# A change to a kernel

A Trainium2 kernel in Tile for eight cores. Each change is traced through the code before it is run; then its result is given, and at the end why.

## The inputs

From the reference program:

~~~python
kernel_name = 'mk_adj_resnorm_d2_adj_r2_3a7ebd'
_drawn_inputs = setup_float32
def setup_float32(seed: int=0):
    np.random.seed(seed)
    _w = jnp.asarray
    def _rec_inputs():
        import jax
        import jax.numpy as jnp
        _gk = jax.random.key(0)
        x = 7.22e-05 + 1 * jax.random.normal(jax.random.fold_in(_gk, 1), (16, 512, 128), jnp.float32)
        _a = jax.random.bernoulli(jax.random.fold_in(_gk, 2), 0.03125, (512, 512))
        _a = jnp.logical_or(_a, jnp.swapaxes(_a, -1, -2))
        _a = jnp.logical_or(_a, jnp.eye(512, dtype=bool))
        _af = _a.astype(jnp.float32)
        _af = _af * jax.random.uniform(jax.random.fold_in(_gk, 3), (512, 512), jnp.float32, 0.05, 0.000976562)
        adj = _af
        return (x, adj)
    x, adj = _rec_inputs()
    def _L0_gnn_setup():
        import jax, jax.numpy as jnp
        import numpy as np
        N_STEPS = 8
        SPATIAL_SCALE = 1.0
        key = jax.random.key(0)
        ks = jax.random.split(key, 6)
        B, N, D = (32, 512, 128)
        x = jax.random.normal(ks[0], (B, N, D), dtype=jnp.float32)
        adj_mx = jax.random.uniform(ks[1], (N, N), dtype=jnp.float32) / N
        alpha_train = jnp.ones((N,), dtype=jnp.float32)
        w = jnp.eye(D, dtype=jnp.float32) + 0.01 * jax.random.normal(ks[2], (D, D), dtype=jnp.float32)
        d = jax.random.uniform(ks[3], (D,), dtype=jnp.float32)
        fc_in_w = jax.random.normal(ks[4], (D, D), dtype=jnp.float32) * (1.0 / np.sqrt(D))
        fc_in_b = jnp.zeros((D,), dtype=jnp.float32)
        return {'x': x, 'adj_mx': adj_mx, 'alpha_train': alpha_train, 'w': w, 'd': d, 'fc_in_w': fc_in_w, 'fc_in_b': fc_in_b, 'vt': 0}
    _L0_gnn_all = _L0_gnn_setup()
    _L0_gnn_in = {k: v for k, v in _L0_gnn_all.items() if k in ('alpha_train', 'w', 'd', 'fc_in_w', 'fc_in_b')}
    del _L0_gnn_all
    def _L1_gnn_setup():
        import jax, jax.numpy as jnp
        import numpy as np
        B, N, IN_DIM, OUT_DIM, H = (2, 2048, 128, 128, 4)
        HEAD_DIM = OUT_DIM // H
        EDGE_P = 0.01
        key = jax.random.key(0)
        k1, k2, k3 = jax.random.split(key, 3)
        h = jax.random.normal(k1, (B, N, IN_DIM), dtype=jnp.float32)
        W = jax.random.normal(k2, (IN_DIM, 3 * OUT_DIM), dtype=jnp.float32) / np.sqrt(IN_DIM)
        adj = (jax.random.uniform(k3, (N, N)) < EDGE_P).astype(jnp.float32)
        adj = jnp.maximum(adj, jnp.eye(N, dtype=jnp.float32))
        return {'h': h, 'W': W, 'adj': adj}
    _L1_gnn_all = _L1_gnn_setup()
    _L1_gnn_in = {k: v for k, v in _L1_gnn_all.items() if k in ('W',)}
    del _L1_gnn_all
    return {'x': x, 'adj': adj, 'L0_gnn_alpha_train': _L0_gnn_in['alpha_train'], 'L0_gnn_w': _L0_gnn_in['w'], 'L0_gnn_d': _L0_gnn_in['d'], 'L0_gnn_fc_in_w': _L0_gnn_in['fc_in_w'], 'L0_gnn_fc_in_b': _L0_gnn_in['fc_in_b'], 'L1_gnn_W': _L1_gnn_in['W']}
def setup_float32(seed=0):
    import zlib
    import numpy as np
    out = dict(_drawn_inputs(seed))
    spreads = {'L0_gnn_alpha_train': (1.0, 0.2), 'L0_gnn_fc_in_b': (0.0, 0.1)}
    factors = {}
    for name, (base, spread) in spreads.items():
        noise = np.random.default_rng([zlib.crc32(name.encode()), seed]).standard_normal(out[name].shape)
        drawn = base * np.exp(spread * noise) if base else spread * noise
        out[name] = jnp.asarray(drawn.astype(out[name].dtype))
    for name, factor in factors.items():
        out[name] = (out[name] * factor).astype(out[name].dtype)
    return out
def setup_inputs():
    return {k: jnp.asarray(v).astype(jnp.bfloat16) for k, v in setup_float32(0).items()}
~~~

## The kernel

This version passes the check below.

~~~python
from math import comb
import concourse.bass as bass
from concourse import mybir
from concourse.masks import make_identity
AF = mybir.ActivationFunctionType
ALU = mybir.AluOpType
ET = mybir.EngineType
BF = mybir.dt.bfloat16
F32 = mybir.dt.float32
U16 = mybir.dt.uint16
STEPS = 8
DT = 1.0 / STEPS
GROUP = [list(range(8))]
def input_shard_spec():
    return {"x": (("core_a", "core_b", "hbm"), None, None)}
PIECES = ((0, (0, 1)), (0, (2, 3)), (1, (0, 1)), (1, (2,)), (1, (3,)))
WARM = 8
BIAS = {}
class Buf:
    def __init__(self, kind, early=0):
        self.kind, self.early, self.users, self.slot, self.tile = kind, early, [], None, None
class Op:
    def __init__(self, eng, dur, fn, deps, order, bufs, lag):
        self.eng, self.dur, self.fn, self.lag = eng, dur, fn, lag
        self.deps = [d for d in deps if d is not None]
        self.order = [d for d in order if d is not None]
        self.bufs = bufs
        self.tag = self.neg = None
        for b in bufs:
            if b.users and b.users[0] not in self.deps:
                self.order.append(b.users[0])
            b.users.append(self)
        self.start = self.end = None
        self.prio = 0.0
class Plan:
    LOOK = 0.6
    SAME = {"A": 140, "V": 60, "G": 60}
    HOP = {"P": 200, "A": 150, "V": 150, "G": 150, "D": 600}
    def __init__(self):
        self.ops, self.tag = [], "init"
    def __call__(self, eng, dur, fn, deps=(), order=(), bufs=(), lag=0):
        o = Op(eng, dur if isinstance(dur, dict) else {eng: dur}, fn, deps, order, list(bufs), lag)
        o.tag = self.tag
        self.ops.append(o)
        return o
    def ready(self, d, eng):
        if d.chosen == eng:
            return d.end + d.lag + self.SAME.get(eng, 0)
        return d.end + d.lag + self.HOP.get(d.chosen, 0)
    def rank(self, bias=None):
        succ = {}
        for o in self.ops:
            for d in o.deps:
                succ.setdefault(id(d), []).append((o, 170 + d.lag))
            for d in o.order:
                succ.setdefault(id(d), []).append((o, 0))
        for o in reversed(self.ops):
            o.path = min(o.dur.values()) + max([n.path + h for n, h in succ.get(id(o), [])], default=0.0)
            o.prio = o.path + (bias or {}).get(o.tag, 0.0)
        return succ
    def schedule(self, slots, bias=None):
        succ = self.rank(bias)
        wait = {}
        cand = {e: [] for e in "PAVGDS"}
        def enter(o):
            for e in o.dur:
                r = max([self.ready(d, e) for d in o.deps] + [d.start for d in o.order], default=0.0)
                cand[e].append((-o.prio, o.seq, r, o))
                cand[e].sort(key=lambda c: c[:2])
        for i, o in enumerate(self.ops):
            o.seq, o.start, o.end = i, None, None
            for b in o.bufs:
                b.slot = b.tile = None
                b.left = len(b.users)
                b.until = 0.0
        for o in self.ops:
            wait[id(o)] = sum(d.end is None for d in o.deps) + sum(d.start is None for d in o.order)
            if not wait[id(o)]:
                enter(o)
        done, t = [], 0.0
        free = {"P": 1650.0, "A": 1400.0, "V": 300.0, "G": 3500.0, "D": 0.0, "S": 4000.0}
        avail = {k: 0.0 for k in slots if k[0] == "M" or len(k) == 3}
        def pick(b):
            if b.slot is not None:
                return b.slot
            if b.kind == "S":
                names = ["S0", "S1", "S2"]
            else:
                names = (["M0", "M1"], ["M0", "M1", "S2a", "S2b"], ["M0", "M1", "S2a", "S2b", "S1a", "S1b", "S0a", "S0b"])[b.early]
            for k in names:
                if all(avail[q] is not None and avail[q] <= t for q in ([k + "a", k + "b"] if b.kind == "S" else [k])):
                    return k
            return None
        def parts(b):
            return [b.slot + "a", b.slot + "b"] if b.kind == "S" else [b.slot]
        while len(done) < len(self.ops):
            issued = False
            for e in "PAVGDS":
                if free[e] > t:
                    continue
                hold = None
                for c in cand[e]:
                    o, r = c[3], c[2]
                    if r > t:
                        if len(o.dur) == 1 and (hold is None or r < hold):
                            hold = r
                        continue
                    if hold is not None and hold < t + self.LOOK * o.dur[e]:
                        continue
                    if len(o.dur) > 1 and any(x != e and free[x] <= t and o.dur[x] < o.dur[e] for x in o.dur):
                        continue
                    got = [pick(b) for b in o.bufs]
                    if any(g is None for g in got):
                        continue
                    for b, g in zip(o.bufs, got):
                        b.slot = g
                        for q in parts(b):
                            avail[q] = None
                    o.start, o.chosen = t, e
                    o.end = free[e] = t + o.dur[e] * (1.6 if e == "P" and t < 5000 else 1.0)
                    done.append(o)
                    for x in o.dur:
                        cand[x] = [k for k in cand[x] if k[3] is not o]
                    for n, _ in succ.get(id(o), []):
                        wait[id(n)] -= 1
                        if not wait[id(n)]:
                            enter(n)
                    for b in o.bufs:
                        b.left -= 1
                        b.until = max(b.until, o.end)
                        if not b.left:
                            for q in parts(b):
                                avail[q] = b.until + 100
                    issued = True
                    break
            if not issued:
                nxt = [f for f in free.values() if f > t] + [v for v in avail.values() if v is not None and v > t]
                nxt += [c[2] for l in cand.values() for c in l if c[2] > t]
                assert nxt, "no schedule"
                t = min(nxt)
        return done
def pe(n, cols):
    return n * max(27, cols * 0.513 + 2)
def vp(n):
    return 65 + 1.04 * n
def vs(n):
    return 65 + 0.52 * n
def ap(n):
    return 51 + n / 1.2
def kernel(tc, ins, outs):
    nc = tc.nc
    x, adj = ins["x"], ins["adj"]
    alpha, w, d = ins["L0_gnn_alpha_train"], ins["L0_gnn_w"], ins["L0_gnn_d"]
    fcw, fcb, W = ins["L0_gnn_fc_in_w"], ins["L0_gnn_fc_in_b"], ins["L1_gnn_W"]
    out = outs[0]
    with (
        tc.sbuf_pool(name="sb", bufs=1) as sb,
        tc.psum_pool(name="ps", bufs=1) as ps,
        tc.manual_schedule(engines={ET.PE, ET.Activation, ET.DVE, ET.SP, ET.Pool}),
    ):
        def mm(o, lhsT, rhs, start=False, stop=True):
            nc.tensor.matmul(o, lhsT=lhsT, rhs=rhs, start=start, stop=stop, skip_group_check=True)
        al = sb.tile([128, 4], BF, name="al")
        nc.sync.dma_start(out=al[:], in_=alpha.rearrange("(p t) -> p t", t=4))
        wt = sb.tile([128, 128], BF, name="wt")
        nc.sync.dma_start(out=wt[:], in_=w[:, :])
        An = sb.tile([128, 4, 512], BF, name="An")
        adj_v = adj.rearrange("(p t) m -> p t m", p=128)
        for t in range(4):
            nc.sync.dma_start(out=An[:, t, :], in_=adj_v[:, t, :])
        ident = sb.tile([128, 128], BF, name="ident")
        make_identity(nc, ident[:])
        dcol = sb.tile([128, 1], BF, name="dcol")
        nc.gpsimd.dma_start(out=dcol[:], in_=d.rearrange("(p o) -> p o", o=1))
        bcol = sb.tile([128, 1], BF, name="bcol")
        nc.gpsimd.dma_start(out=bcol[:], in_=fcb.rearrange("(p o) -> p o", o=1))
        xs = sb.tile([128, 2, 4, 128], BF, name="xs")
        nc.sync.dma_start(out=xs[:], in_=x.rearrange("b (p t) d -> p b t d", p=128))
        fw = sb.tile([128, 128], BF, name="fw")
        nc.sync.dma_start(out=fw[:], in_=fcw[:, :])
        Wt = sb.tile([128, 384], BF, name="Wt")
        nc.sync.dma_start(out=Wt[:], in_=W[:, :])
        nc.scalar.preload_act_table_set("natural_log_exp_and_others")
        dz = sb.tile([128, 512], BF, name="dz")
        nc.vector.memset(dz[:], 0.0)
        pid = nc.tensor.partition_id()
        eps = sb.tile([128, 1], F32, name="eps")
        nc.vector.memset(eps[:], 1e-5)
        nhalf = sb.tile([128, 4], F32, name="nhalf")
        nc.vector.memset(nhalf[:], -0.5)
        Qs = sb.tile([128, 9, 16], BF, name="Qs")
        Bz = sb.tile([128, 9, 128], BF, name="Bz")
        binom = sb.tile([128, 144], BF, name="binom")
        nc.gpsimd.memset(Bz[:], 0.0)
        nc.gpsimd.memset(Qs[:, 0, :], 0.0)
        for k in range(9):
            nc.gpsimd.memset(binom[:, 16 * k : 16 * k + 16], float(comb(8, k)))
            nc.gpsimd.tensor_scalar(Bz[:, k, k : k + 1], bcol[:], float(comb(8, k)), None, op0=ALU.mult)
        v = sb.tile([128, 2, 4, 4, 33], BF, name="v")
        nc.gpsimd.memset(v[:, :, :, :, 32:33], 1.0)
        offd = sb.tile([128, 128], U16, name="offd")
        nc.gpsimd.tensor_scalar(offd[:], ident[:], 0.0, 65535.0, op0=ALU.is_equal, op1=ALU.mult)
        heads = sb.tile([128, 128], BF, name="heads")
        nc.gpsimd.memset(heads[:], 0.0)
        for h in range(4):
            nc.gpsimd.memset(heads[32 * h : 32 * h + 32, 32 * h : 32 * h + 32], 1.0)
        ones = sb.tile([128, 1], BF, name="ones")
        nc.gpsimd.memset(ones[:], 1.0)
        Uc = sb.tile([128, 4, 128], BF, name="Uc")
        nc.gpsimd.memset(Uc[:], 0.0)
        nc.gpsimd.memset(Uc[:, :, 8:9], 1.0)
        banks = {"M0": 0, "M1": 1}
        for i in range(3):
            banks[f"S{i}"] = banks[f"S{i}a"] = 2 + 2 * i
            banks[f"S{i}b"] = 3 + 2 * i
        def T(b):
            if b.tile is None:
                shape = [128, 2, 512] if b.kind == "S" else [128, 512]
                b.tile = ps.tile(shape, F32, name=f"ps{len(T.made)}", offset=2048 * banks[b.slot])
                T.made.append(b)
            return b.tile[:]
        T.made = []
        wu = ps.tile([128, 512], F32, name="wu", offset=2048)
        def f4(b):
            return T(b).rearrange("p (t c) -> p t c", t=4)
        def bf(b):
            return T(b).bitcast(BF)
        A2s = sb.tile([128, 64, 4], BF, name="A2s")
        A3s = sb.tile([128, 64, 4], BF, name="A3s")
        A2T = sb.tile([128, 512, 4], BF, name="A2T")
        A3T = sb.tile([128, 512, 4], BF, name="A3T")
        every = [sb.tile([128, 8, 256], BF, name=f"every{i}") for i in range(4)]
        PG = sb.tile([128, 8, 160], BF, name="PG")
        Pmine = sb.tile([128, 160], BF, name="Pmine")
        Ptmp = sb.tile([128, 144], F32, name="Ptmp")
        Rs = sb.tile([128, 9, 16], BF, name="Rs")
        ctx = tc.collective(replica_groups=GROUP, shared_outs=[A2T[:], A3T[:], PG[:]] + [ev[:] for ev in every], sems=8)
        cc = ctx.__enter__()
        op = Plan()
        def arrive(t):
            o = op("D", 0, None)
            o.start = o.end = t
            o.chosen = "D"
            op.ops.remove(o)
            return o
        i_al, i_wt, i_d, i_b = arrive(2000), arrive(2600), arrive(3300), arrive(3700)
        i_an = [arrive(3150 + 400 * t) for t in range(4)]
        i_xs, i_fw, i_W = arrive(5200), arrive(5400), arrive(5700)
        def copy(e, o, i):
            if e == "A":
                nc.scalar.copy(o, i)
            else:
                nc.vector.tensor_copy(o, i)
        def evac(n):
            return {"A": ap(n), "V": vp(n)}
        ca = sb.tile([128, 4], F32, name="ca")
        u1 = sb.tile([128, 4], F32, name="u1")
        nca = sb.tile([128, 4], F32, name="nca")
        ujunk = sb.tile([128, 512], BF, name="ujunk")
        o1 = op("A", 100, lambda e: nc.scalar.activation(ca[:], al[:], AF.Exp, scale=-1.0), [i_al])
        def f(e):
            nc.vector.tensor_scalar(ca[:], ca[:], 1.0, 2.0 / DT, op0=ALU.add, op1=ALU.mult)
            nc.vector.reciprocal(ca[:], ca[:])
        o_ca = op("V", 300, f, [o1])
        o_nca = op("V", 60, lambda e: nc.vector.tensor_scalar(nca[:], ca[:], -1.0, None, op0=ALU.mult), [o_ca])
        op.tag = "W"
        prev = None
        for i in range(WARM):
            prev = op("P", 133, lambda e: mm(wu[:, 0:256], dz[:, 0:128], dz[:, 0:256], start=True), order=[prev])
        op.tag = "A"
        AT = sb.tile([128, 4, 512], BF, name="AT")
        AnS = sb.tile([128, 4, 512], BF, name="AnS")
        MK = sb.tile([128, 4, 512], U16, name="MK")
        dgv = sb.tile([128, 4, 128], BF, name="dgv")
        dgm = sb.tile([128, 4, 128], U16, name="dgm")
        o_at, o_ans, o_raw, o_u1 = [], [], [], []
        for t in range(4):
            op.tag = "A"
            def f(e, t=t):
                if e == "A":
                    nc.scalar.activation(AnS[:, t, :], An[:, t, :], AF.Copy, scale=ca[:, t : t + 1])
                else:
                    nc.vector.tensor_scalar(AnS[:, t, :], An[:, t, :], ca[:, t : t + 1], None, op0=ALU.mult)
            o = op("AV", {"A": 575, "V": 263}, f, [i_an[t], o_ca])
            o = op(
                "V",
                190,
                lambda e, t=t: nc.vector.scalar_tensor_tensor(AnS[:, t, t::4], ident[:], nca[:, t : t + 1], AnS[:, t, t::4], op0=ALU.mult, op1=ALU.add),
                [o, o_nca],
            )
            o_ans.append(o)
            o_u1.append(op("A", 700, lambda e, t=t: nc.scalar.activation(ujunk[:], AnS[:, t, :], AF.Copy, accum_out=u1[:, t : t + 1]), [o]))
            b = Buf("M", 2)
            def f(e, t=t, b=b):
                for s in range(4):
                    nc.tensor.transpose(bf(b)[:, s * 128 : (s + 1) * 128], AnS[:, t, s::4], ident[:])
            o = op("P", pe(4, 128), f, [o], bufs=[b])
            o_at.append(
                op("AV", {"A": 478, "V": 331}, lambda e, t=t, b=b: copy(e, AT[:, :, t * 128 : (t + 1) * 128], bf(b)[:, 0:512].rearrange("p (s c) -> p s c", s=4)), [o], bufs=[b])
            )
            op.tag = "raw"
            def f(e, t=t):
                nc.gpsimd.tensor_tensor(dgv[:, t, :], An[:, t, t::4], ident[:], op=ALU.mult)
            o_raw.append(op("G", 350, f, [i_an[t]]))
        o_u1 = op("V", 80, lambda e: nc.vector.tensor_copy(Uc[:, :, 7], u1[:]), o_u1)
        o_mk = op("V", 610, lambda e: nc.vector.tensor_scalar(MK[:], AT[:], 0.0, 65535.0, op0=ALU.not_equal, op1=ALU.mult), o_at)
        o = op("V", 220, lambda e: nc.vector.tensor_scalar(dgm[:], dgv[:], 0.0, 65535.0, op0=ALU.not_equal, op1=ALU.mult), o_raw)
        o_mks = []
        for t in range(4):
            def f(e, t=t):
                blk = MK[:, t, t * 128 : (t + 1) * 128]
                nc.gpsimd.tensor_tensor(blk, blk, offd[:], op=ALU.min)
                nc.gpsimd.tensor_tensor(blk, blk, dgm[:, t, :], op=ALU.max)
            o_mks.append(op("G", 700, f, [o_mk, o]))
        op.tag = "R"
        ImR = sb.tile([128, 128], BF, name="ImR")
        R1 = sb.tile([128, 128], BF, name="R1")
        R2 = sb.tile([128, 128], BF, name="R2")
        dc = sb.tile([128, 1], F32, name="dc")
        wT = sb.tile([128, 128], BF, name="wT")
        wTs = sb.tile([128, 128], BF, name="wTs")
        b1 = Buf("M", 2)
        o = op("P", pe(1, 128), lambda e: nc.tensor.transpose(bf(b1)[:, 0:128], wt[:], ident[:]), [i_wt], bufs=[b1])
        oc = op("V", 75, lambda e: nc.vector.tensor_scalar(dc[:], dcol[:], 0.0, 1.0, op0=ALU.max, op1=ALU.min), [i_d])
        o1 = op("V", 131, lambda e: nc.vector.tensor_copy(wT[:], bf(b1)[:, 0:128]), [o], bufs=[b1])
        o2 = op("V", 200, lambda e: nc.vector.tensor_scalar(wTs[:], bf(b1)[:, 0:128], dc[:, 0:1], DT, op0=ALU.mult, op1=ALU.mult), [o, oc], bufs=[b1])
        b2 = Buf("M", 2)
        o = op("P", pe(1, 128), lambda e: mm(T(b2)[:, 0:128], wTs[:], wT[:], start=True), [o1, o2], bufs=[b2])
        o_R1 = op("V", 200, lambda e: nc.vector.scalar_tensor_tensor(R1[:], ident[:], 1.0 - DT, T(b2)[:, 0:128], op0=ALU.mult, op1=ALU.add), [o], bufs=[b2])
        o_imr = op("V", 200, lambda e: nc.vector.scalar_tensor_tensor(ImR[:], ident[:], DT, T(b2)[:, 0:128], op0=ALU.mult, op1=ALU.subtract), [o], bufs=[b2])
        b2b = Buf("M", 2)
        o = op("P", pe(1, 128), lambda e: mm(T(b2b)[:, 0:128], R1[:], R1[:], start=True), [o_R1], bufs=[b2b])
        o_R2 = op("V", 198, lambda e: nc.vector.tensor_copy(R2[:], T(b2b)[:, 0:128]), [o], bufs=[b2b])
        b = Buf("M", 2)
        o = op("P", 100, lambda e, b=b: mm(T(b)[:, 0:16], ident[:], ident[:, bass.ds(pid * 16, 16)], start=True), [arrive(2900)], bufs=[b])
        o_Rs = {0: op("V", 80, lambda e, b=b: nc.vector.tensor_copy(Rs[:, 0, :], T(b)[:, 0:16]), [o], bufs=[b])}
        for lhs, o_l, src_e, dst_e, n in ((R1, o_R1, 0, 1, 1), (R2, o_R2, 0, 2, 2), (R2, o_R2, 2, 4, 2), (R2, o_R2, 4, 6, 2), (R2, o_R2, 6, 8, 1)):
            b = Buf("M", 2)
            o = op("P", 27, lambda e, b=b, lhs=lhs, src_e=src_e, n=n: mm(T(b)[:, 0 : 16 * n], lhs[:], Rs[:, src_e : src_e + n, :], start=True), [o_l, o_Rs[src_e + n - 1]], bufs=[b])
            o = op("V", 65 + 16 * n, lambda e, b=b, dst_e=dst_e, n=n: nc.vector.tensor_copy(Rs[:, dst_e : dst_e + n, :], T(b)[:, 0 : 16 * n].rearrange("p (n c) -> p n c", n=n)), [o], bufs=[b])
            for i in range(n):
                o_Rs[dst_e + i] = o
        o_Q = {1: op("V", 65, lambda e: nc.vector.tensor_scalar(Qs[:, 1, :], Rs[:, 0, :], DT, None, op0=ALU.mult), [o_Rs[0]])}
        for e_ in range(1, 8):
            b = Buf("M", 2)
            o = op("P", 27, lambda e, b=b, e_=e_: mm(T(b)[:, 0:16], ImR[:], Qs[:, e_, :], start=True), [o_imr, o_Q[e_]], bufs=[b])
            o_Q[e_ + 1] = op(
                "V",
                85,
                lambda e, b=b, e_=e_: nc.vector.scalar_tensor_tensor(Qs[:, e_ + 1, :], Rs[:, e_, :], DT * comb(8, e_), T(b)[:, 0:16], op0=ALU.mult, op1=ALU.add),
                [o, o_Rs[e_]],
                bufs=[b],
            )
        o_QI = op("V", 80, lambda e: nc.vector.tensor_tensor(Qs[:, 8, :], Qs[:, 8, :], Rs[:, 0, :], op=ALU.add), [o_Q[8]])
        b = Buf("M", 2)
        def f(e, b=b):
            mm(T(b)[:, 0:144], fw[:], Rs[:].rearrange("p e c -> p (e c)"), start=True)
            for k in range(9):
                mm(T(b)[:, 144:160], Bz[:, k, :], Rs[:, k, :])
        o = op("P", 400, f, [i_fw, i_b, o_Rs[8]], bufs=[b])
        o1 = op("V", 215, lambda e, b=b: nc.vector.tensor_tensor(Ptmp[:], T(b)[:, 0:144], binom[:], op=ALU.mult), [o], bufs=[b])
        o2 = op("V", 80, lambda e, b=b: nc.vector.tensor_copy(Pmine[:, 144:160], T(b)[:, 144:160]), [o], bufs=[b])
        o3 = op("V", 220, lambda e: nc.vector.tensor_tensor(Pmine[:, 0:144], Ptmp[:], Qs[:].rearrange("p e c -> p (e c)"), op=ALU.add), [o1, o_QI])
        def f(e):
            cc.remote_dma_broadcast_einops(PG[:], Pmine[:], remote_sem=cc.sems[2], repeat="R p f -> S p R f")
            cc.wait_inc(cc.sems[2], 16, acquire=[PG[:]])
        o_PG = op("G", 100, f, [o2, o3], lag=2200)
        def Pk(k):
            return PG[:, :, (8 - k) * 16 : (8 - k) * 16 + 16]
        o_P = {k: o_PG for k in range(9)}
        op.tag = "F"
        GW = sb.tile([128, 2, 128], BF, name="GW")
        GM = sb.tile([128, 128], F32, name="GM")
        GP = sb.tile([128, 128], BF, name="GP")
        tr4 = sb.tile([1, 4], F32, name="tr4")
        ok4 = sb.tile([1, 4], F32, name="ok4")
        okn = sb.tile([1, 1], F32, name="okn")
        flag = sb.tile([1, 1], mybir.dt.int32, name="flag")
        g_w = []
        for i in range(2):
            b = Buf("M", 2)
            o = op("P", pe(1, 128), lambda e, b=b, i=i: mm(T(b)[:, 0:128], Wt[:, 128 * i : 128 * i + 128], Wt[:, 128 * i : 128 * i + 128], start=True), [i_W], bufs=[b])
            g_w.append(op("V", 200, lambda e, b=b, i=i: nc.vector.tensor_tensor(GW[:, i, :], T(b)[:, 0:128], heads[:], op=ALU.mult), [o], bufs=[b]))
        b = Buf("M", 2)
        def f(e, b=b):
            for i in range(2):
                mm(T(b)[:, 128 * i : 128 * i + 128], GW[:, i, :], GW[:, 1 - i, :], start=(i == 0))
        o = op("P", pe(2, 128), f, g_w, bufs=[b])
        o = op("V", 200, lambda e, b=b: nc.vector.tensor_copy(GM[:], T(b)[:, 0:128]), [o], bufs=[b])
        o = op("V", 200, lambda e, b=b: nc.vector.tensor_tensor(GP[:], T(b)[:, 128:256], GM[:], op=ALU.mult), [o], bufs=[b])
        b = Buf("M", 2)
        o = op("P", pe(1, 128), lambda e, b=b: mm(T(b)[0:1, 0:128], ones[:], GP[:], start=True), [o], bufs=[b])
        def f(e, b=b):
            nc.vector.tensor_reduce(tr4[:], T(b)[0:1, 0:128].rearrange("p (h c) -> p h c", h=4), axis=mybir.AxisListType.X, op=ALU.add)
            nc.vector.tensor_scalar(ok4[:], tr4[:], (75.0 * 32.0**0.5 / 128.0) ** 4, None, op0=ALU.is_lt)
            nc.vector.tensor_reduce(okn[:], ok4[:], axis=mybir.AxisListType.X, op=ALU.add)
            nc.vector.tensor_scalar(flag[:], okn[:], 3.5, None, op0=ALU.is_lt)
        o = op("V", 560, f, [o], bufs=[b])
        guard = {}
        def f(e):
            guard["bad"] = nc.values_load(
                flag[0:1, 0:1], engines=(ET.PE, ET.Activation, ET.DVE), min_val=0, max_val=1, skip_runtime_bounds_check_because="flag"
            )
        o_flag = op("V", 100, f, [o], lag=300)
        sm = sb.tile([128, 512], F32, name="sm")
        mb = sb.tile([128, 512], F32, name="mb")
        sE = sb.tile([128, 512], BF, name="sE")
        sET = sb.tile([128, 512], BF, name="sET")
        smx = sb.tile([128, 1], F32, name="smx")
        srs = sb.tile([128, 1], F32, name="srs")
        def safe_softmax(bank, bb, ts):
            for t in ts:
                nc.vector.tensor_scalar(mb[:], An[:, t, :], 0.0, -1e30, op0=ALU.is_equal, op1=ALU.mult)
                for h in range(4):
                    hs = slice(32 * h, 32 * h + 32)
                    mm(bank[:, 0:512], qT[hs, bb, t * 128 : (t + 1) * 128], kT[hs, bb, :].rearrange("p (s q) -> p q s", s=4), start=True)
                    nc.vector.tensor_tensor(sm[:], bank[:, 0:512], mb[:], op=ALU.add)
                    nc.vector.tensor_reduce(smx[:], sm[:], axis=mybir.AxisListType.X, op=ALU.max)
                    nc.vector.tensor_scalar(smx[:], smx[:], -(32.0**-0.5), None, op0=ALU.mult)
                    nc.scalar.activation(sE[:], sm[:], AF.Exp, scale=32.0**-0.5, bias=smx[:, 0:1])
                    tb = bank.bitcast(BF)
                    for s in range(4):
                        nc.tensor.transpose(tb[:, s * 128 : (s + 1) * 128], sE[:, s::4], ident[:])
                    nc.vector.tensor_copy(sET[:], tb[:, 0:512])
                    for s in range(4):
                        mm(bank[:, 0:33], sET[:, s * 128 : (s + 1) * 128], v[:, bb, s, h, :], start=(s == 0))
                    nc.vector.reciprocal(srs[:], bank[:, 32:33])
                    nc.vector.tensor_scalar(r2[:, bb, t, h, :], bank[:, 0:32], srs[:, 0:1], None, op0=ALU.mult)
        op.tag = "A2"
        def power_slice(src, dst, deps):
            b = Buf("M", 2)
            def f(e):
                pa = T(b)[:, 0:256].rearrange("p (s c) -> p s c", s=4)
                for s in range(4):
                    for t in range(4):
                        mm(pa[:, s], AnS[:, t, s::4], src(t), start=(s == 0 and t == 0))
            o = op("P", pe(16, 64), f, deps, bufs=[b])
            return op(
                "A",
                ap(256),
                lambda e: nc.scalar.copy(dst[:].rearrange("p c s -> p s c"), T(b)[:, 0:256].rearrange("p (s c) -> p s c", s=4)),
                [o],
                bufs=[b],
            )
        o_a2s = power_slice(lambda t: AT[:, t, bass.ds(pid * 64, 64)], A2s, o_at + o_ans)
        o_a3s = power_slice(lambda t: A2s[:, :, t], A3s, [o_a2s])
        col = {}
        def send_pow(src, dst, sem):
            def f(e):
                cc.remote_dma_broadcast_einops(
                    dst[:].rearrange("p (r c) s -> p r (c s)", r=8), src[:].rearrange("p c s -> p (c s)"), remote_sem=sem, repeat="R p f -> S p R f"
                )
                cc.wait_inc(sem, 16, acquire=[dst[:]])
            return f
        o_A2T = op("G", 300, send_pow(A2s, A2T, cc.sems[0]), [o_a2s], lag=1900)
        o_A3T = op("G", 300, send_pow(A3s, A3T, cc.sems[1]), [o_a3s], order=[o_A2T], lag=2400)
        op.tag = "u"
        UT = sb.tile([128, 512], BF, name="UT")
        def u_step(lhs, c_in, c_out, n, deps):
            b = Buf("M", 2)
            halves = []
            for h in range(2):
                def f(e, h=h):
                    pu = T(b)[:, 0:16].rearrange("p (t c) -> p t c", t=4)
                    for t in (2 * h, 2 * h + 1):
                        for s in range(4):
                            mm(pu[:, t, 0:n], lhs(s, t), Uc[:, s, c_in : c_in + n], start=(h == 0 and t == 0 and s == 0))
                halves.append(op("P", pe(8, 1), f, deps, bufs=[b]))
            return op(
                "V",
                75,
                lambda e: nc.vector.tensor_copy(Uc[:, :, c_out : c_out + n], T(b)[:, 0:16].rearrange("p (t c) -> p t c", t=4)[:, :, 0:n]),
                halves,
                bufs=[b],
            )
        def lhs_a(s, t):
            return AT[:, s, t * 128 : (t + 1) * 128]
        def lhs_a3(s, t):
            return A3T[:, t * 128 : (t + 1) * 128, s]
        o = u_step(lhs_a, 7, 6, 1, o_at + [o_u1])
        o = u_step(lhs_a3, 6, 3, 3, [o, o_A3T])
        o = u_step(lhs_a3, 3, 0, 3, [o])
        b3 = Buf("M", 2)
        def f(e):
            for t in range(4):
                nc.tensor.transpose(bf(b3)[:, t * 128 : (t + 1) * 128], Uc[:, t, :], ident[:])
        o = op("P", pe(4, 128), f, [o], bufs=[b3])
        o_UT = op("AV", {"A": 478, "V": 331}, lambda e: copy(e, UT[:], bf(b3)[:, 0:512]), [o], bufs=[b3])
        o_C = o_PG
        xT = sb.tile([128, 2, 512], BF, name="xT")
        LT = sb.tile([128, 2, 2, 512], BF, name="LT")
        ys = sb.tile([128, 2, 2, 4, 128], BF, name="ys")
        x1 = sb.tile([128, 2, 4, 128], BF, name="x1")
        x1T = sb.tile([128, 2, 512], BF, name="x1T")
        qT = sb.tile([128, 2, 512], BF, name="qT")
        kT = sb.tile([128, 2, 512], BF, name="kT")
        yout = sb.tile([128, 2, 4, 128], BF, name="yout")
        r2 = sb.tile([128, 2, 4, 4, 32], F32, name="r2")
        lnt = {}
        def ln_tiles(key):
            if key not in lnt:
                lnt[key] = (
                    sb.tile([128, 4, 6], F32, name=f"st{key}"),
                    sb.tile([128, 4, 2], F32, name=f"mv{key}"),
                    sb.tile([128, 4], F32, name=f"rs{key}"),
                    sb.tile([128, 4], F32, name=f"ve{key}"),
                    sb.tile([128, 4, 2], F32, name=f"nm{key}"),
                )
            return lnt[key]
        def ln_rstd(key, ts, src_deps, bufs_t, src, on_act):
            st, mv, rs, ve, nm = ln_tiles(key)
            t0, t1 = ts[0], ts[-1] + 1
            so = []
            for t in ts:
                def f(e, t=t):
                    nc.vector.bn_stats(st[:, t, :], src(t))
                so.append(op("V", 200, f, src_deps[t], bufs=[bufs_t[t]] if bufs_t else []))
            def f(e):
                for t in ts:
                    nc.vector.bn_aggr(mv[:, t, :], st[:, t, :])
            o = op("V", 75 * len(ts) + 60, f, so)
            neg = op("V", 65, lambda e: nc.vector.tensor_scalar(nm[:, t0:t1, 0], mv[:, t0:t1, 0], -1.0, None, op0=ALU.mult), [o]) if on_act else None
            if on_act:
                def f(e):
                    nc.scalar.activation(rs[:, t0:t1], mv[:, t0:t1, 1], AF.Ln, bias=eps[:, 0:1])
                    nc.scalar.activation(rs[:, t0:t1], rs[:, t0:t1], AF.Exp, scale=-0.5)
                o = op("A", 430, f, [o])
                o.neg = neg
                return o
            o = op("V", 70, lambda e: nc.vector.tensor_scalar(ve[:, t0:t1], mv[:, t0:t1, 1], 1e-5, None, op0=ALU.add), [o])
            return op("G", 350 + 160 * len(ts), lambda e: nc.gpsimd.tensor_tensor(rs[:, t0:t1], ve[:, t0:t1], nhalf[:, t0:t1], op=ALU.pow), [o])
        def ln_apply(key, t, dst, src, dep, bufs, dur):
            st, mv, rs, ve, nm = ln_tiles(key)
            def f(e):
                if e == "A":
                    nc.scalar.activation(nm[:, t, 1:2], nm[:, t, 0:1], AF.Copy, scale=rs[:, t : t + 1])
                    nc.scalar.activation(dst, src(t), AF.Identity, scale=rs[:, t : t + 1], bias=nm[:, t, 1:2])
                    return
                eng = nc.gpsimd if e == "G" else nc.vector
                eng.tensor_scalar(dst, src(t), mv[:, t, 0:1], rs[:, t : t + 1], op0=ALU.subtract, op1=ALU.mult)
            return op("AV" if isinstance(dur, dict) and "A" in dur else "V", dur, f, [dep] + ([dep.neg] if dep.neg else []), bufs=bufs)
        o_x1 = {}
        o_q, o_k, o_v = {}, {}, {}
        for bb in range(2):
            op.tag = f"x{bb}"
            early = 2 if bb == 0 else 1
            b = Buf("M", 2)
            def f(e, b=b, bb=bb):
                for t in range(4):
                    nc.tensor.transpose(bf(b)[:, t * 128 : (t + 1) * 128], xs[:, bb, t, :], ident[:])
            o = op("P", pe(4, 128), f, [i_xs], bufs=[b])
            o_xT = [op("AV", {"A": 478, "V": 331}, lambda e, b=b, bb=bb: copy(e, xT[:, bb, :], bf(b)[:, 0:512]), [o], bufs=[b])]
            for i in range(2):
                b = Buf("M", early)
                parts = []
                for s in range(4):
                    def f(e, b=b, bb=bb, i=i, s=s):
                        rhs = AT[:, s, :] if i == 0 else A2T[:, :, s]
                        mm(T(b), xs[:, bb, s, :], rhs, start=(s == 0))
                    parts.append(op("P", pe(1, 512), f, [i_xs] + (o_at if i == 0 else [o_A2T]), order=parts[:1], bufs=[b]))
                o_xT.append(op("AV", evac(512), lambda e, b=b, bb=bb, i=i: copy(e, LT[:, bb, i, :], T(b)), parts, bufs=[b]))
            def base(i, t, bb=bb):
                return xT[:, bb, t * 128 : (t + 1) * 128] if i == 0 else LT[:, bb, i - 1, t * 128 : (t + 1) * 128]
            op.tag = f"l{bb}"
            halves = ((0, 1), (2, 3)) if bb == 0 else ((0, 1, 2, 3),)
            o_y = None
            for j in (2, 1, 0):
                bufs_t, done_t = {}, {}
                new_y = []
                for ts in halves:
                    b = Buf("M", early)
                    n = len(ts)
                    acc = []
                    for i in range(3):
                        def f(e, b=b, j=j, i=i, base=base, ts=ts):
                            for t in ts:
                                mm(f4(b)[:, t].rearrange("p (r c) -> p r c", r=8), base(i, t), Pk(3 * j + i), start=(i == 0 and t == ts[0]))
                        acc.append(op("P", pe(n, 128), f, [o_xT[i], o_P[3 * j + i]], order=acc[:1], bufs=[b]))
                    if j == 0:
                        def f(e, b=b, ts=ts):
                            for t in ts:
                                mm(f4(b)[:, t].rearrange("p (r c) -> p r c", r=8), UT[:, t * 128 : (t + 1) * 128], PG[:, :, 144:160])
                        acc.append(op("P", pe(n, 128), f, [o_UT, o_C], order=acc[:1], bufs=[b]))
                    if j < 2:
                        fin = []
                        for t in ts:
                            def f(e, b=b, t=t, j=j, bb=bb):
                                for s in range(4):
                                    mm(f4(b)[:, t], A3T[:, t * 128 : (t + 1) * 128, s], ys[:, bb, j, s, :])
                            fin.append(op("P", pe(4, 128), f, [o_A3T] + o_y, order=acc[:1] + fin[-1:], bufs=[b]))
                        acc += fin
                    if j > 0:
                        for h in range(2 if n == 4 else 1):
                            tt = ts[2 * h : 2 * h + 2]
                            new_y.append(
                                op(
                                    "AV",
                                    evac(256),
                                    lambda e, b=b, bb=bb, j=j, tt=tt: copy(e, ys[:, bb, j - 1, tt[0] : tt[0] + 2, :], f4(b)[:, tt[0] : tt[0] + 2, :]),
                                    acc,
                                    bufs=[b],
                                )
                            )
                    for t in ts:
                        bufs_t[t], done_t[t] = b, acc
                o_y = new_y
            def src(t, bufs_t=bufs_t):
                return f4(bufs_t[t])[:, t, :]
            op.tag = f"n{bb}"
            key = f"a{bb}"
            b = Buf("M", early)
            tr, o_x1[bb] = [], []
            for ts in halves:
                o = ln_rstd(key, ts, done_t, bufs_t, src, True)
                aps = [ln_apply(key, t, x1[:, bb, t, :], src, o, [bufs_t[t]], {"V": 320, "A": 270}) for t in ts]
                o_x1[bb] += aps
                for t, oa in zip(ts, aps):
                    o = op("P", pe(1, 128), lambda e, b=b, bb=bb, t=t: nc.tensor.transpose(bf(b)[:, t * 128 : (t + 1) * 128], x1[:, bb, t, :], ident[:]), [oa], bufs=[b])
                    tr.append(o)
            ev = []
            for h in range(2):
                ev.append(op("AV", {"A": 264, "V": 200}, lambda e, b=b, bb=bb, h=h: copy(e, x1T[:, bb, 256 * h : 256 * h + 256], bf(b)[:, 256 * h : 256 * h + 256]), tr[2 * h : 2 * h + 2], bufs=[b]))
            for which, dst, res in ((1, kT, o_k), (0, qT, o_q)):
                b = Buf("M", early)
                o = op("P", pe(1, 512), lambda e, b=b, bb=bb, which=which: mm(T(b), Wt[:, 128 * which : 128 * which + 128], x1T[:, bb, :], start=True), ev + [i_W], bufs=[b])
                res[bb] = op("AV", evac(512), lambda e, b=b, bb=bb, dst=dst: copy(e, dst[:, bb, :], T(b)), [o], bufs=[b])
            b = Buf("M", early)
            def f(e, b=b, bb=bb):
                for t in range(4):
                    mm(f4(b)[:, t], x1T[:, bb, t * 128 : (t + 1) * 128], Wt[:, 256:384], start=(t == 0))
            o = op("P", pe(4, 128), f, ev + [i_W], bufs=[b])
            o_v[bb] = op("AV", evac(512), lambda e, b=b, bb=bb: copy(e, v[:, bb, :, :, 0:32], T(b).rearrange("p (t h e) -> p t h e", t=4, h=4)), [o], bufs=[b])
        NE = 8
        E = [sb.tile([128, 2, 512], BF, name=f"E{i}") for i in range(NE)]
        prev_exp, avs, prev_send, prev_dma = None, [], None, None
        for piece, (bb, ts) in enumerate(PIECES):
            op.tag = f"s{piece}"
            nt, t0, last = len(ts), ts[0], piece == len(PIECES) - 1
            nj = 4 // nt
            po = Buf("M")
            av_acc = []
            rcp = sb.tile([128, nt, 4, 1], F32, name=f"rcp{piece}")
            icols = slice(128 * t0, 128 * (t0 + nt))
            for hp in range(2):
                for jp in range(nt):
                    g = len(avs)
                    Et = E[g % NE]
                    b = Buf("S")
                    def f(e, b=b, bb=bb, icols=icols, hp=hp, jp=jp, nj=nj):
                        S = T(b).rearrange("p h (j i) -> p h j i", j=nj)
                        for jj in range(nj):
                            for hh in range(2):
                                h, jt = 2 * hp + hh, nj * jp + jj
                                mm(S[:, hh, jj, :], kT[32 * h : 32 * h + 32, bb, jt * 128 : (jt + 1) * 128], qT[32 * h : 32 * h + 32, bb, icols], start=True)
                    o = op("P", 370, f, [o_q[bb], o_k[bb]], bufs=[b])
                    o = op(
                        "A",
                        ap(1024),
                        lambda e, b=b, Et=Et: nc.scalar.activation(Et[:].rearrange("p h c -> p (h c)"), T(b).rearrange("p b i -> p (b i)"), AF.Exp, scale=32.0**-0.5),
                        [o],
                        order=[prev_exp] + ([avs[g - NE]] if g >= NE else []),
                        bufs=[b],
                    )
                    prev_exp = o
                    def f(e, Et=Et, icols=icols, jp=jp, nj=nj):
                        Eu = Et[:].bitcast(U16).rearrange("p h (j i) -> p h j i", j=nj)
                        nc.vector.tensor_tensor(Eu, Eu, MK[:, nj * jp : nj * jp + nj, icols].unsqueeze(1).broadcast_to([128, 2, nj, icols.stop - icols.start]), op=ALU.bitwise_and)
                    o = op("V", 602, f, [o] + o_mks)
                    warm = 0
                    def f(e, po=po, Et=Et, bb=bb, hp=hp, jp=jp, nj=nj, nt=nt, warm=warm):
                        pv = T(po)[:, 0 : 132 * nt].rearrange("p (i h e) -> p i h e", i=nt, h=4)
                        Ev = Et[:].rearrange("p h (j i c) -> p h j i c", j=nj, i=nt)
                        for jj in range(nj):
                            for it in range(nt):
                                for hh in range(2):
                                    h = 2 * hp + hh
                                    mm(pv[:, it, h, :], Ev[:, hh, jj, it, :], v[:, bb, nj * jp + jj, h, :], start=(hp == 0 and jp == 0 and jj == 0 and it == 0 and hh == 0))
                        for _ in range(warm):
                            mm(T(po)[:, 264:512], dz[:, 0:128], dz[:, 0:248])
                    o = op("P", pe(8, 33) + 110 + warm * 128, f, [o, o_v[bb]], order=av_acc[:1], bufs=[po])
                    av_acc.append(o)
                    avs.append(o)
            op.tag = f"o{piece}"
            r2p = r2[:, bb, t0 : t0 + nt]
            r2f = r2p.rearrange("p t h e -> p t (h e)")
            def f(e, po=po, r2p=r2p, bb=bb, ts=ts, nt=nt, rcp=rcp):
                pv = T(po)[:, 0 : 132 * nt].rearrange("p (i h e) -> p i h e", i=nt, h=4)
                nc.vector.reciprocal(rcp[:], pv[:, :, :, 32:33])
                nc.vector.tensor_tensor(r2p, pv[:, :, :, 0:32], rcp[:].broadcast_to([128, nt, 4, 32]), op=ALU.mult)
                with tc.If(guard["bad"]):
                    safe_softmax(T(po), bb, ts)
            o = op("V", (580, 390)[2 - nt], f, av_acc + [o_flag], bufs=[po])
            x1p = x1[:, bb, t0 : t0 + nt, :]
            if nt == 1:
                o = op("V", 198, lambda e, r2f=r2f, x1p=x1p: nc.vector.tensor_tensor(r2f, r2f, x1p, op=ALU.add), [o])
            else:
                o = op("G", 640, lambda e, r2f=r2f, x1p=x1p: nc.gpsimd.tensor_tensor(r2f, r2f, x1p, op=ALU.add), [o])
            key = f"b{piece}"
            def src(t, bb=bb):
                return r2[:, bb, t].rearrange("p h e -> p (h e)")
            o = ln_rstd(key, ts, {t: [o] for t in range(4)}, None, src, last)
            aps = [ln_apply(key, t, yout[:, bb, t, :], src, o, [], {"V": 256, "A": 270} if last else {"G": 700}) for t in ts]
            dst = every[min(piece, 3)]
            dst = dst[:] if nt == 2 else dst[:, :, 128 * (t0 - 2) : 128 * (t0 - 1)]
            def f(e, bb=bb, t0=t0, nt=nt, piece=piece, dst=dst):
                sem = cc.sems[3 + piece]
                cc.remote_dma_broadcast_einops(dst, yout[:, bb, t0 : t0 + nt, :].rearrange("p t d -> p (t d)"), remote_sem=sem, repeat="R p f -> S p R f")
                cc.wait_inc(sem, 16, acquire=[dst])
            o = op("G", 100, f, aps, order=[prev_send], lag=500)
            prev_send = o
            dma = op("D", 728 * nt, lambda e: None, [o] + ([prev_dma] if prev_dma else []))
            prev_dma = dma
            if ts == (2,):
                first_half = dma
                continue
            if nt == 1:
                t0, nt = 2, 2
            o = op("S", 400, lambda e, bb=bb, t0=t0, nt=nt, piece=piece: nc.sync.dma_start(
                out=out[bb::2].rearrange("r (p t) d -> p r t d", p=128)[:, :, t0 : t0 + nt, :],
                in_=every[min(piece, 3)][:].rearrange("p r (t d) -> p r t d", t=nt),
            ), [dma], lag=800)
            prev_dma = op("D", 1600, lambda e: None, [o])
        for o in op.schedule(banks, BIAS):
            o.fn(o.chosen)
        ctx.__exit__(None, None, None)
~~~

## The check

Each version is built for the chip and then run in the instruction-level simulator with its race detector on. The run must end, and the outputs must be finite and agree with the reference within bounds. A version can fail by a data race, a semaphore race, a deadlock, NaN or inf, wrong values, a read of memory that it has not written, or a refusal by the build. The simulator fills memory that was never written with NaN and refuses most reads of bytes that still belong to an earlier tile. Tile gives a tile its slot at its first write; tiles of one tag take their slots in the order in which the code first writes them, while other ready work may be reordered; a deadlock over slots is found when the kernel is built.

## Change 1, to the kernel above

~~~diff
--- before.py
+++ after.py
@@ -14,7 +14,7 @@
 def input_shard_spec():
     return {"x": (("core_a", "core_b", "hbm"), None, None)}
 PIECES = ((0, (0, 1)), (0, (2, 3)), (1, (0, 1)), (1, (2,)), (1, (3,)))
-WARM = 8
+WARM = 14
 BIAS = {}
 class Buf:
     def __init__(self, kind, early=0):
@@ -220,7 +220,6 @@
                 T.made.append(b)
             return b.tile[:]
         T.made = []
-        wu = ps.tile([128, 512], F32, name="wu", offset=2048)
         def f4(b):
             return T(b).rearrange("p (t c) -> p t c", t=4)
         def bf(b):
@@ -264,9 +263,9 @@
         o_ca = op("V", 300, f, [o1])
         o_nca = op("V", 60, lambda e: nc.vector.tensor_scalar(nca[:], ca[:], -1.0, None, op0=ALU.mult), [o_ca])
         op.tag = "W"
-        prev = None
+        prev, wb = None, Buf("M", 2)
         for i in range(WARM):
-            prev = op("P", 133, lambda e: mm(wu[:, 0:256], dz[:, 0:128], dz[:, 0:256], start=True), order=[prev])
+            prev = op("P", 133, lambda e: mm(T(wb)[:, 0:256], dz[:, 0:128], dz[:, 0:256], start=True), order=[prev], bufs=[wb])
         op.tag = "A"
         AT = sb.tile([128, 4, 512], BF, name="AT")
         AnS = sb.tile([128, 4, 512], BF, name="AnS")
~~~

### Trace

1. Hunks, in order.
 - Hunk 1: `WARM` goes from 8 to 14, so six more warm-up matmuls.
 - Hunk 2: the tile `wu` (PSUM offset 2048, bank 1) is gone.
 - Hunk 3: `wb = Buf("M", 2)` is created. Each warm-up matmul writes `T(wb)[:, 0:256]` and is registered with `bufs=[wb]`. The bank is now chosen by the planner.

2. Names. `wu` appeared only at its definition and in the warm-up lambda, and both are changed. The new lambda runs late, inside `op.schedule`, so is `wb` rebound before then? Later buffers are `b`, `b1`, `b2`, `b2b`, `b3` and `po`; no line assigns `wb` again. `T` and `dz` are not rebound either. `T` is defined before the loop and called after it.

3. Shape and legality. `T(wb)` gives `[128, 512]` F32, one 2 KiB bank. The matmul writes 256 columns from SBUF operands `dz[:, 0:128]` and `dz[:, 0:256]`. `nc.vector.memset(dz[:], 0.0)` covers all 512 columns and is emitted before any planned op. Contraction over 128 partitions and output on 128 partitions are legal.

4. Duplicate order edges. Trip 0: `prev` is None and is filtered out, and `wb.users` is empty. Trip 1: `order=[op0]`, and `Op.__init__` appends `b.users[0]`, op0 again. Could the count get stuck? `wait` sums the list, giving 2; `succ[op0]` holds op1 twice. Issuing op0 lowers it 2 to 1 to 0, and `enter` runs once, at 0. Trip 7: order is op6 and op0, wait 2, cleared when op6 starts. Trip 13: op12 and op0, likewise. No op is entered twice or left behind.

5. Slot choice. At t=1650 PE becomes free and op0 is ready. `pick` walks M0 first; `avail["M0"]` is 0, so `wb.slot = "M0"`, bank 0, offset 0, and `avail["M0"]` becomes None. Middle trips return the held slot. After op13, `left` falls from 14 to 0 and `avail["M0"] = until + 100`. Only then can another Buf take M0.

6. Can the low priority of the chain hold M0 for ever? The largest warm path is about 14·133 = 1862, below most of the other work. The ops have no data deps, so any PE gap admits one. The first PE inputs (`i_wt` at 2600 plus a 600 hop) are ready near 3200. From 1650 at 133·1.6 ≈ 213 each, about seven run before that; the rest fall into gaps while the adjacency arrives and is scaled. The `hold` test only postpones, since every `r` is finite. M0 comes back at some finite time.

7. Meanwhile, is there room? Early Bufs there have `early=2` and may use M1, S2a, S2b, S1a, S1b, S0a and S0b: seven banks. The heavier holders, the `l0` accumulators, wait for `o_PG`, whose lag alone is 2200 after the R chain. The warm chain should be over by then. A different schedule could in principle meet `assert nxt, "no schedule"`, but nothing here shows a cycle: the warm ops wait for no other slot.

8. Bank reuse. Could the next M0 tile meet a late warm-up write? Ops are emitted in `done` order, and a new holder appears only after op13 is emitted. Its first writer is PE as well; the Trainium skill's PSUM page says matmuls start and complete in program order. DVE or ACT reads of that next tile wait on its own matmul, issued after the warm-ups. So no engine touches bank 0 beside a warm-up. Under the old code the planner did not know of bank 1's use; the new form is stricter.

9. Stale bits. Do later groups depend on what the warm-up left? Accumulating groups open with `start=True` (for example `start=(i == 0 and t == ts[0])`), and the Trainium skill's PSUM page says such a matmul clears the written bits of the whole bank over the quadrants it writes. Columns 144:160 of the `Bz` group then overwrite first. Bank 1 without warm-up zeros is therefore harmless, and `wb` is never read.

10. Shifted order of the other ops. Does any op lean on timing rather than a dep? `Uc` column 7 has `o_u1`; `Rs` entries chain through `o_Rs`; `UT` has `o_UT`; the flag has `o_flag`. The Pool sends use separate semaphores, `cc.sems[0]` to `cc.sems[7]`, and the one plan serves all cores. No gap found.

11. Weighing: no fault was found. The riskiest access is the warm-up write into bank 0 shared with later M0 tiles, closed by `avail[q] = None` until `b.left` reaches 0. A small residue remains for a changed slot plan. The forecast is a pass.

Verdict before the run: it passes the check (chance of passing: 93 in 100).

### Result

The version passed the check.

## Why change 1 passed

A near version deadlocked:

~~~text
concourse.bass_interp.DeadlockException: Deadlock detected!
Tile ps1_290 (needed by I-291, InstMatmult from kernel.py::162) is waiting for a slot of tag 'offset=2048 bytes=2048 bufs=1 align_bytes=32' of pool 'ps' (bufs=1); all of that tag's slots are held by wu_173.
If the tiles on a line above must be live at the same time, raise bufs= for their tag or give some of them another tag.
If tiles on the same bytes must be live at the same time, give one of them other bytes, for example with offset= or a larger ring window.
Core 0, ins I-292, InstMatmult from kernel.py::162 deadlocked waiting for instruction I-291, InstMatmult from kernel.py::162 to start in instruction I-292
[cut]
~~~

From that version to this one:

~~~diff
--- before.py
+++ after.py
@@ -221,5 +221,4 @@
             return b.tile[:]
         T.made = []
-        wu = ps.tile([128, 512], F32, name="wu", offset=2048)
         def f4(b):
             return T(b).rearrange("p (t c) -> p t c", t=4)
@@ -265,7 +264,7 @@
         o_nca = op("V", 60, lambda e: nc.vector.tensor_scalar(nca[:], ca[:], -1.0, None, op0=ALU.mult), [o_ca])
         op.tag = "W"
-        prev = None
+        prev, wb = None, Buf("M", 2)
         for i in range(WARM):
-            prev = op("P", 133, lambda e: mm(wu[:, 0:256], dz[:, 0:128], dz[:, 0:256], start=True), order=[prev])
+            prev = op("P", 133, lambda e: mm(T(wb)[:, 0:256], dz[:, 0:128], dz[:, 0:256], start=True), order=[prev], bufs=[wb])
         op.tag = "A"
         AT = sb.tile([128, 4, 512], BF, name="AT")
~~~

It could most easily have broken where a warm-up tile and a scheduled tile share a bank while the PE order interleaves their writes. `bufs=[wb]` closes that. `pick` gives the first warm-up M0, `avail[q] = None` blocks M0, and only the fourteenth warm-up's `b.left` reaching 0 frees it. Every warm-up therefore precedes the next M0 tile in `done`.

The near version has `wu` fixed at `offset=2048`, bank 1, which is also M1, and the planner is not told. By the planner's numbers (not run), the first seven warm-ups start at 1650 + 212.8k, for k from 0 to 6. At 3139.6 the `hold` test keeps the eighth back, since the `wt` transpose, ready at 3200, falls inside its look-ahead of 0.6·133. That transpose takes M0 at 3200, and the eighth warm-up follows at about 3308. The `Rs` seed matmul, ready at 3500, then takes M1 at about 3521 as the second tile made, likely `ps1_290` and I-291, with six warm-ups still to come. The message says the slot is "held by wu_173" and that I-292 waits for I-291 to start; I-292 is likely a remaining warm-up. `wu` cannot be released before its last writer, which stands behind I-291 on PE.

The rule, from the message: with `bufs=1`, a tile waits for its tag's slot until the holder is released. The original kernel was protected by `WARM = 8`: by the same numbers, all eight come before the first M1 tile.

On a chip. No chip run of this version is shown, and a pass in the simulator leaves that open.

The trace in hindsight. The forecast was right. Step 5 decided it, with step 8: the bank is held until the fourteenth warm-up is emitted, and "the old code the planner did not know of bank 1's use". The trace did not follow that last remark to the deadlock it causes with 14 warm-ups.

Step 2 is false in "runs late, inside `op.schedule`": `schedule` calls no `fn`; the lambdas run in the loop `for o in op.schedule(banks, BIAS)` through `o.fn(o.chosen)`, after it returns. The conclusion on `wb` stands.

The recounts of 1862 in step 6 and of seven banks in step 7 hold. Step 7 left the `"no schedule"` assertion and a slot cycle open; the pass settles both for this plan.

To carry over. When matmuls are added on a fixed-offset PSUM tile beside a planner that hands out the same bank, check that the tile's last use is still emitted before the planner's first tile there, or that the tile is registered with the planner.
